# A change to a kernel

A Trainium2 kernel in Tile for eight cores. Each change is traced through the code before it is run; then its result is given, and at the end why.

## The inputs

From the reference program:

~~~python
kernel_name = 'mk_decoder_preln_d1_seqx_r2_f0b5b6'
~~~

The reference program's inputs, by name, type and shape, before any split over the cores:

~~~text
x: bfloat16 [2, 2048, 512]
ctx_1024: bfloat16 [2, 77, 512]
L0_attn_W_q: bfloat16 [512, 512]
L0_attn_W_k: bfloat16 [512, 512]
L0_attn_W_v: bfloat16 [512, 512]
L0_attn_W_o: bfloat16 [512, 512]
L0_ffn_weights: bfloat16 [512, 512]
L0_ffn_scale: bfloat16 [512]
L0_ffn_bias: bfloat16 [512]
~~~

## The kernel

This version passes the check below.

~~~python
import ml_dtypes
import numpy as np
import concourse.bass as bass
from concourse import mybir
B, S, D, H, DK, FC = 2, 2048, 512, 16, 32, 77
EPS = 1e-5
GELU_A = 0.044715
GELU_C = 1.5957691216057308
NPT = 22
def input_shard_spec():
    heads = (("core_b", "hbm"), None)
    return {
        "x": ("core_a", None, None),
        "ctx_1024": ("core_a", None, None),
        "L0_attn_W_q": heads,
        "L0_attn_W_k": heads,
        "L0_attn_W_v": heads,
    }
def _tables():
    inv = 1.0 / 10000.0 ** (np.arange(0, DK, 2, dtype=np.float32) / DK)
    ang = np.arange(S, dtype=np.float32)[None, :] * inv[:, None].astype(np.float32)
    cos = np.repeat(np.cos(ang), 2, axis=0)
    sin = np.repeat(np.sin(ang), 2, axis=0)
    sin[0::2] *= -1.0
    t = np.stack([np.tile(cos, (4, 1)), np.tile(sin, (4, 1))], axis=1)
    t = t.reshape(128, 2, 4, 512).transpose(2, 0, 1, 3)
    return np.ascontiguousarray(t).astype(np.float16)
class Clock:
    LAT = 0.2
    def __init__(self):
        self.t = {"pe": 0.0, "act": 0.0, "dve": 0.0, "pool": 0.0}
        self.mode = None
    def op(self, eng, cost, ready=0.0):
        start = max(self.t[eng], ready + self.LAT)
        self.t[eng] = start + cost
        return self.t[eng]
    def pe(self, cols, mode, ready=0.0):
        start = max(self.t["pe"] + (0.11 if mode != self.mode else 0.0), ready + self.LAT)
        self.mode = mode
        self.t["pe"] = start + cols / 1950.0
        return self.t["pe"]
def kernel(tc, ins, outs):
    nc = tc.nc
    bf, f32, f16 = mybir.dt.bfloat16, mybir.dt.float32, mybir.dt.float16
    AF, ALU, ET = mybir.ActivationFunctionType, mybir.AluOpType, mybir.EngineType
    x, ctx = ins["x"], ins["ctx_1024"]
    out = outs[0]
    group = [list(range(8))]
    ck = Clock()
    rope_d = nc.inline_tensor(_tables(), name="rope_tables")
    cst = np.zeros((128, 256), np.float32)
    cst[:, :128] = np.eye(128)
    cst[np.arange(128), 128 + (np.arange(128) ^ 1)] = 1.0
    cst_d = nc.inline_tensor(cst.astype(ml_dtypes.bfloat16), name="const_mats")
    pid_pe = nc.tensor.partition_id()
    pid_sp = nc.sync.partition_id()
    slot0 = nc.tensor.snap((pid_pe // 4) * 4)
    tok0 = nc.sync.snap((pid_sp % 4) * 128)
    with (
        tc.manual_schedule(engines={ET.PE, ET.Activation, ET.DVE, ET.Pool, ET.SP}),
        tc.sbuf_pool(name="const", bufs=1) as cp,
        tc.sbuf_pool(name="xin", bufs=2) as xp,
        tc.sbuf_pool(name="work", bufs=2) as wp,
        tc.sbuf_pool(name="once", bufs=1) as w1,
        tc.sbuf_pool(name="pt", bufs=NPT) as pp,
        tc.psum_pool(name="sps", bufs=2) as sps,
        tc.psum_pool(name="ops", bufs=1) as ops,
        tc.psum_pool(name="mps", bufs=2) as mps,
    ):
        V_, A_, G_, T_ = nc.vector, nc.scalar, nc.gpsimd, nc.tensor
        xg = [cp.tile([128, 4, 512], bf, name=f"xg{grp}") for grp in range(4)]
        rope = [cp.tile([128, 2, 512], f16, name=f"rope{grp}") for grp in range(4)]
        cmat = cp.tile([128, 256], bf, name="cmat")
        ident, pswap = cmat[:, 0:128], cmat[:, 128:256]
        for n in range(4):
            nc.sync.dma_start(out=xg[0][:, n, :], in_=x[0, n * 128 : (n + 1) * 128, :])
        wraw = {}
        A_.dma_start(out=cmat[:], in_=cst_d[:, :])
        for nm in ("q", "k", "v"):
            wraw[nm] = cp.tile([128, 512], bf, name=f"w{nm}")
            A_.dma_start(out=wraw[nm][:], in_=ins[f"L0_attn_W_{nm}"][:, :])
        A_.dma_start(out=rope[0][:], in_=rope_d[0])
        A_.preload_act_table_set("natural_log_exp_and_others")
        for grp in range(1, 4):
            nc.sync.dma_start(
                out=xg[grp][:],
                in_=x[0, grp * 512 : (grp + 1) * 512, :].rearrange("(n p) d -> p n d", p=128),
            )
            nc.sync.dma_start(out=rope[grp][:], in_=rope_d[grp])
        wo_raw = cp.tile([128, 4, 512], bf, name="wo_raw")
        nc.sync.dma_start(out=wo_raw[:], in_=ins["L0_attn_W_o"][:, :].rearrange("(n p) d -> p n d", p=128))
        wf_raw = cp.tile([128, 4, 512], bf, name="wf_raw")
        nc.sync.dma_start(out=wf_raw[:], in_=ins["L0_ffn_weights"][:, :].rearrange("(n p) d -> p n d", p=128))
        ctx_sb = cp.tile([FC, 512], bf, name="ctx_sb")
        nc.sync.dma_start(out=ctx_sb[:], in_=ctx[0, :, :])
        fscale = cp.tile([128, 4], bf, name="fscale")
        with nc.allow_non_contiguous_dma("small per-row scale"):
            nc.sync.dma_start(out=fscale[:], in_=ins["L0_ffn_scale"][:].rearrange("(n p) -> p n", p=128))
        biasb = cp.tile([128, 512], bf, name="biasb")
        nc.sync.dma_start(out=biasb[:], in_=ins["L0_ffn_bias"][:].unsqueeze(0).to_broadcast([128, 512]))
        xown = []
        for j in range(4):
            t = cp.tile([128, 512], bf, name=f"xown{j}")
            nc.sync.dma_start(out=t[:], in_=x[0, bass.ds(tok0 + j * 512, 128), :])
            xown.append(t)
        dummy = cp.tile([128, 512], bf, name="dummy")
        V_.memset(dummy[:], 0.5)
        epsc = cp.tile([128, 1], f32, name="epsc")
        V_.memset(epsc[:], EPS)
        ones = cp.tile([128, 32], bf, name="ones")
        V_.memset(ones[:], 1.0)
        neghalf = cp.tile([128, 4], f32, name="neghalf")
        G_.memset(neghalf[:], -0.5)
        masks, pads, zero1 = [], [], cp.tile([128, 1], f32, name="zero1")
        G_.memset(zero1[:], 0.0)
        for m in range(2):
            t = cp.tile([128, 1], f32, name=f"mask{m}")
            for r in range(4):
                G_.memset(t[32 * r : 32 * r + 32, :], 1.0 if r % 2 == m else 0.0)
            masks.append(t)
        for m in range(2):
            t = cp.tile([128, 1], f32, name=f"pad{m}")
            G_.memset(t[:], 0.0)
            for i in range(2):
                r = 64 * i + 32 * (1 - m)
                G_.memset(t[r : r + 1, :], 1.0)
            pads.append(t)
        def warm(n):
            w = mps.tile([128, 512], f32, name="m")
            for _ in range(n):
                T_.matmul(w[:], dummy[:, 0:128], dummy[:], start=True, stop=True)
        warm(6)
        xT = [cp.tile([128, 4, 512], bf, name=f"xT{grp}") for grp in range(4)]
        KZ = [[cp.tile([128, 512], bf, name=f"K{p}_{g}") for p in range(2)] for g in range(4)]
        QZ = [[cp.tile([128, 512], bf, name=f"Q{p}_{g}") for p in range(2)] for g in range(4)]
        V = [cp.tile([128, 4, 128], bf, name=f"V{grp}") for grp in range(4)]
        mv = [cp.tile([128, 4, 2], f32, name=f"mv{grp}") for grp in range(4)]
        nb = [cp.tile([128, 4], f32, name=f"nb{grp}") for grp in range(4)]
        rs = [cp.tile([128, 4], f32, name=f"rs{grp}") for grp in range(4)]
        def stats(grp, n):
            st = wp.tile([128, 6], f32, name="st")
            V_.bn_stats(st[:], xg[grp][:, n, :])
            V_.bn_aggr(mv[grp][:, n, :], st[:])
        def masked(eng, dst, src, m, is_k, sl=slice(0, 512)):
            eng.tensor_scalar(dst[:, sl], src, masks[m][:, 0:1], (pads[m] if is_k else zero1)[:, 0:1], ALU.mult, ALU.add)
        wT = {}
        def wtrans(nm):
            if nm == "v":
                ps = mps.tile([128, 4, 128], bf, name="m")
                for dt in range(4):
                    T_.transpose(ps[:, dt, :], wraw[nm][:, dt * 128 : (dt + 1) * 128], ident)
                t = cp.tile([128, 4, 128], bf, name="wTv")
            else:
                ps = sps.tile([128, 4, 256], f32, name="s")
                for dt in range(4):
                    T_.matmul(ps[:, dt, :], wraw[nm][:, dt * 128 : (dt + 1) * 128], cmat[:], start=True, stop=True)
                t = cp.tile([128, 4, 256], bf, name=f"wT{nm}")
            wT[nm] = t
            return ps, t
        def ln_exp(lo, hi):
            lv = wp.tile([128, 4], f32, name="lv")
            A_.activation(lv[:, lo:hi], mv[0][:, lo:hi, 1], AF.Ln, bias=epsc[:, 0:1])
            A_.activation(rs[0][:, lo:hi], lv[:, lo:hi], AF.Exp, scale=-0.5)
        xh = {}
        def normalise_x(eng, grp, n):
            t = wp.tile([128, 512], bf, name=f"xh{n % 2}")
            if eng is V_:
                V_.tensor_scalar(t[:], xg[grp][:, n, :], mv[grp][:, n, 0:1], rs[grp][:, n : n + 1], ALU.subtract, ALU.mult)
            else:
                G_.tensor_scalar(t[:], xg[grp][:, n, :], rs[grp][:, n : n + 1], nb[grp][:, n : n + 1], ALU.mult, ALU.add)
            xh[grp, n] = t
        def neg_mean_rstd(grp, lo, hi):
            G_.tensor_tensor(out=nb[grp][:, lo:hi], in0=mv[grp][:, lo:hi, 0], in1=rs[grp][:, lo:hi], op=ALU.mult)
            G_.tensor_scalar(nb[grp][:, lo:hi], nb[grp][:, lo:hi], -1.0, 0.0, ALU.mult, ALU.add)
        def xtrans(grp, n):
            ps = mps.tile([128, 4, 128], bf, name="m")
            for dt in range(4):
                T_.transpose(ps[:, dt, :], xh[grp, n][:, dt * 128 : (dt + 1) * 128], ident)
            return ps
        def evac_x(eng, ps, grp, n):
            dst = xT[grp][:, :, n * 128 : (n + 1) * 128]
            if eng is A_:
                A_.activation(dst, ps[:], AF.Copy)
            else:
                V_.tensor_copy(dst, ps[:])
        for n in range(4):
            stats(0, n)
        psq, tq = wtrans("q")
        psk, tk = wtrans("k")
        ln_exp(0, 2)
        A_.activation(tq[:], psq[:], AF.Copy)
        neg_mean_rstd(0, 1, 2)
        normalise_x(G_, 0, 1)
        normalise_x(V_, 0, 0)
        ln_exp(2, 4)
        A_.activation(tk[:], psk[:], AF.Copy)
        normalise_x(V_, 0, 2)
        normalise_x(V_, 0, 3)
        p = xtrans(0, 0)
        evac_x(V_, p, 0, 0)
        p = xtrans(0, 1)
        evac_x(V_, p, 0, 1)
        p = xtrans(0, 2)
        evac_x(A_, p, 0, 2)
        p = xtrans(0, 3)
        evac_x(V_, p, 0, 3)
        psv, tv = wtrans("v")
        A_.activation(tv[:], psv[:], AF.Copy)
        stats(1, 0)
        stats(1, 1)
        def rot0(nm, sl):
            res = []
            for half in range(2):
                t = ops.tile([128, 2, 512], f32, name="O") if nm == "k" and False else mps.tile([128, 512], f32, name="m")
                for dt in range(4):
                    T_.matmul(t[:, sl], wT[nm][:, dt, half * 128 : half * 128 + 128], xT[0][:, dt, sl], start=dt == 0, stop=dt == 3)
                r = wp.tile([128, 512], bf, name=f"t{half + 1}")
                V_.tensor_tensor(out=r[:, sl], in0=t[:, sl], in1=rope[0][:, half, sl], op=ALU.mult)
                res.append(r)
            return res
        full, k0, k1 = slice(0, 512), slice(0, 128), slice(128, 512)
        a, b = rot0("q", full)
        qf = wp.tile([128, 512], bf, name="qkf")
        V_.tensor_tensor(out=qf[:], in0=a[:], in1=b[:], op=ALU.add)
        masked(G_, QZ[0][1], qf[:], 1, False)
        A_.activation(QZ[0][0][:], qf[:], AF.Copy, scale=masks[0][:, 0:1])
        a, b = rot0("k", k0)
        kf = wp.tile([128, 512], bf, name="qkf")
        V_.tensor_tensor(out=kf[:, k0], in0=a[:, k0], in1=b[:, k0], op=ALU.add)
        masked(V_, KZ[0][0], kf[:, k0], 0, True, k0)
        masked(V_, KZ[0][1], kf[:, k0], 1, True, k0)
        a, b = rot0("k", k1)
        V_.tensor_tensor(out=kf[:, k1], in0=a[:, k1], in1=b[:, k1], op=ALU.add)
        masked(G_, KZ[0][0], kf[:, k1], 0, True, k1)
        masked(G_, KZ[0][1], kf[:, k1], 1, True, k1)
        ck.t.update(pe=0.0, act=0.0, dve=1.3, pool=2.2)
        k_ready = [2.2, 1e9, 1e9, 1e9]
        q_ready = [0.0, 1e9, 1e9, 1e9]
        v_ready = [1e9] * 4
        def rotary(nm, grp):
            p1 = mps.tile([128, 512], f32, name="m")
            for dt in range(4):
                T_.matmul(p1[:], wT[nm][:, dt, 0:128], xT[grp][:, dt, :], start=dt == 0, stop=dt == 3)
            e = ck.pe(2048, "f")
            ps = wp.tile([128, 512], bf, name="p1s")
            V_.tensor_copy(ps[:], p1[:])
            e = ck.op("dve", 0.6, e)
            t1 = wp.tile([128, 512], bf, name="t1")
            V_.tensor_tensor(out=t1[:], in0=ps[:], in1=rope[grp][:, 0, :], op=ALU.mult)
            ck.op("dve", 0.335, e)
            yield e, 512
            p2 = mps.tile([128, 512], f32, name="m")
            T_.matmul(p2[:], pswap, ps[:], start=True, stop=True)
            e = ck.pe(512, "f", e)
            t2 = wp.tile([128, 512], bf, name="t2")
            V_.tensor_tensor(out=t2[:], in0=p2[:], in1=rope[grp][:, 1, :], op=ALU.mult)
            e = ck.op("dve", 0.6, e)
            full = wp.tile([128, 512], bf, name="qkf")
            V_.tensor_tensor(out=full[:], in0=t1[:], in1=t2[:], op=ALU.add)
            e = ck.op("dve", 0.335, e)
            dst = (KZ if nm == "k" else QZ)[grp]
            for m in range(2):
                masked(G_, dst[m], full[:], m, nm == "k")
                e = ck.op("pool", 0.75, e)
            (k_ready if nm == "k" else q_ready)[grp] = e
        def v_part(grp):
            ps = mps.tile([128, 4, 128], f32, name="m")
            for n in range(4):
                if n == 2:
                    yield ck.t["pe"], 1024
                for dt in range(4):
                    T_.matmul(ps[:, n, :], xT[grp][:, dt, n * 128 : (n + 1) * 128], wT["v"][:, dt, :], start=dt == 0, stop=dt == 3)
                e = ck.pe(512, "f")
            V_.tensor_copy(V[grp][:], ps[:])
            v_ready[grp] = ck.op("dve", 0.6, e)
        def group_task(grp):
            for n in range(2 if grp == 1 else 0, 4):
                stats(grp, n)
                e = ck.op("dve", 0.68)
            ve = wp.tile([128, 4], f32, name="ve")
            G_.tensor_scalar(ve[:], mv[grp][:, :, 1], 1.0, EPS, ALU.mult, ALU.add)
            G_.tensor_tensor(out=rs[grp][:], in0=ve[:], in1=neghalf[:], op=ALU.pow)
            neg_mean_rstd(grp, 0, 4)
            e = ck.op("pool", 1.4, e)
            r = {}
            for n in range(4):
                eng = G_ if n % 2 else V_
                normalise_x(eng, grp, n)
                r[n] = ck.op("pool" if n % 2 else "dve", 0.75 if n % 2 else 0.33, e)
            for n in (0, 2, 1, 3):
                yield r[n], 512
                ps = xtrans(grp, n)
                e = ck.pe(512, "f", r[n])
                evac_x(V_, ps, grp, n)
                e = ck.op("dve", 0.335, e)
            yield e, 2048
            yield from rotary("k", grp)
            yield ck.t["pe"], 1024
            yield from v_part(grp)
        def v0_task():
            yield 0.0, 1024
            yield from v_part(0)
        def q_task(grp):
            yield 0.0, 2048
            yield from rotary("q", grp)
        late = {}
        def evac_t(dst, src, cols):
            V_.tensor_copy(dst, src)
            return ck.op("dve", 0.065 + cols * 0.52 / 1000)
        def wo_task():
            woT = cp.tile([128, 4, 512], bf, name="woT")
            for g in range(4):
                yield 0.0, 512
                ps = mps.tile([128, 4, 128], bf, name="m")
                for m in range(4):
                    T_.transpose(ps[:, m, :], wo_raw[:, m, g * 128 : (g + 1) * 128], ident)
                ck.pe(512, "f")
                evac_t(woT[:, g, :], ps[:].rearrange("p a b -> p (a b)"), 512)
            late["woT"] = woT
        def wf_task():
            sg = w1.tile([128, 4, 512], bf, name="sgn")
            fs = cp.tile([128, 4], f32, name="fs32")
            fn = cp.tile([128, 4], f32, name="fsn")
            V_.tensor_copy(fs[:], fscale[:])
            V_.tensor_scalar(fn[:], fs[:], -1.0, None, ALU.mult)
            V_.tensor_scalar(fs[:], fs[:], 2.0, None, ALU.mult)
            for n in range(4):
                V_.tensor_scalar(sg[:, n, :], wf_raw[:, n, :], 0.0, fs[:, n : n + 1], ALU.is_ge, ALU.mult)
                V_.tensor_scalar(sg[:, n, :], sg[:, n, :], fn[:, n : n + 1], None, ALU.add)
                e = ck.op("dve", 0.66)
            wfT = cp.tile([128, 4, 512], bf, name="wfT")
            for dt in range(4):
                yield e, 512
                ps = mps.tile([128, 4, 128], bf, name="m")
                for n in range(4):
                    T_.transpose(ps[:, n, :], sg[:, n, dt * 128 : (dt + 1) * 128], ident)
                ck.pe(512, "f")
                evac_t(wfT[:, dt, :], ps[:].rearrange("p a b -> p (a b)"), 512)
            late["wfT"] = wfT
        def ctx_task():
            yield 0.0, 512
            cT = cp.tile([128, 4, FC], bf, name="cT")
            ps = mps.tile([128, 4, 128], bf, name="m")
            for dt in range(4):
                T_.transpose(ps[:, dt, 0:FC], ctx_sb[:, dt * 128 : (dt + 1) * 128], ident[0:FC, 0:FC])
            ck.pe(512, "f")
            evac_t(cT[:], ps[:, :, 0:FC], 4 * FC)
            late["cT"] = cT
        def layer_norm(src, final):
            st = wp.tile([128, 6], f32, name="lst")
            V_.bn_stats(st[:], src[:])
            m = wp.tile([128, 2], f32, name="lmv")
            V_.bn_aggr(m[:], st[:])
            e = ck.op("dve", 0.68)
            r = wp.tile([128, 1], f32, name="lrs")
            if final:
                lv = wp.tile([128, 1], f32, name="llv")
                A_.activation(lv[:], m[:, 1:2], AF.Ln, bias=epsc[:, 0:1])
                A_.activation(r[:], lv[:], AF.Exp, scale=-0.5)
            else:
                ve = wp.tile([128, 1], f32, name="lve")
                G_.tensor_scalar(ve[:], m[:, 1:2], 1.0, EPS, ALU.mult, ALU.add)
                G_.tensor_tensor(out=r[:], in0=ve[:], in1=neghalf[:, 0:1], op=ALU.pow)
                e = ck.op("pool", 0.6, e)
            xn = wp.tile([128, 512], bf, name="lxn")
            V_.tensor_scalar(xn[:], src[:], m[:, 0:1], r[:, 0:1], ALU.subtract, ALU.mult)
            e = ck.op("dve", 0.33, e)
            yield e, 512
            ps = mps.tile([128, 4, 128], bf, name="m")
            for dt in range(4):
                T_.transpose(ps[:, dt, :], xn[:, dt * 128 : (dt + 1) * 128], ident)
            e = ck.pe(512, "f", e)
            xt = wp.tile([128, 4, 128], bf, name="lxt")
            V_.tensor_copy(xt[:], ps[:])
            e = ck.op("dve", 0.33, e)
            return xt, e
        def tail(j, rcv, ready, final=False):
            yield ready, 2048
            wo = mps.tile([128, 512], f32, name="m")
            for g in range(4):
                T_.matmul(wo[:], rcv[:, bass.ds(slot0 + g, 1), :], late["woT"][:, g, :], start=g == 0, stop=g == 3)
            e = ck.pe(2048, "f", ready)
            x1 = wp.tile([128, 512], bf, name="x1")
            V_.tensor_tensor(out=x1[:], in0=wo[:], in1=xown[j][:], op=ALU.add)
            ck.op("dve", 0.6, e)
            xt, e = yield from layer_norm(x1, final)
            yield e, 512
            hp = mps.tile([128, 128], f32, name="m")
            for dt in range(4):
                T_.matmul(hp[:FC, :], late["cT"][:, dt, :], xt[:, dt, :], start=dt == 0, stop=dt == 3)
            e = ck.pe(512, "f", e)
            h = wp.tile([128, 128], f32, name="h")
            V_.tensor_copy(h[:FC], hp[:FC])
            u = wp.tile([128, 128], f32, name="u")
            V_.tensor_tensor(out=u[:FC], in0=h[:FC], in1=h[:FC], op=ALU.mult)
            V_.scalar_tensor_tensor(out=u[:FC], in0=u[:FC], scalar=1.0 / GELU_A, in1=h[:FC], op0=ALU.add, op1=ALU.mult)
            e = ck.op("dve", 0.6, e)
            if not final:
                while ck.t["act"] < e and not state.get("drain"):
                    yield e, 0
            A_.activation(u[:FC], u[:FC], AF.Exp, scale=-GELU_C * GELU_A)
            e = ck.op("act", 0.2, e)
            V_.tensor_scalar(u[:FC], u[:FC], 1.0, None, ALU.add)
            V_.reciprocal(u[:FC], u[:FC])
            g = wp.tile([128, 128], bf, name="g")
            V_.tensor_tensor(out=g[:FC], in0=u[:FC], in1=h[:FC], op=ALU.mult)
            e = ck.op("dve", 1.2, e)
            yield e, 512
            op = mps.tile([128, 512], f32, name="m")
            T_.matmul(op[:], g[:FC, :], ctx_sb[:], start=True, stop=True)
            e = ck.pe(512, "f", e)
            x2 = wp.tile([128, 512], bf, name="x2")
            V_.tensor_tensor(out=x2[:], in0=op[:], in1=x1[:], op=ALU.add)
            ck.op("dve", 0.6, e)
            xt, e = yield from layer_norm(x2, final)
            yield e, 2048
            yp = mps.tile([128, 512], f32, name="m")
            for dt in range(4):
                T_.matmul(yp[:], xt[:, dt, :], late["wfT"][:, dt, :], start=dt == 0, stop=dt == 3)
            e = ck.pe(2048, "f", e)
            y = wp.tile([128, 512], bf, name="y")
            V_.tensor_tensor(out=y[:], in0=yp[:], in1=biasb[:], op=ALU.add)
            V_.tensor_scalar(y[:], y[:], 100.0, -100.0, ALU.min, ALU.max)
            yo = xp.tile([128, 512], bf, name="yo")
            V_.tensor_tensor(out=yo[:], in0=x2[:], in1=y[:], op=ALU.add)
            ck.op("dve", 1.2, e)
            ev = xp.tile([128, 8, 512], bf, name="ev")
            with tc.collective(replica_groups=group, shared_outs=[ev[:]], sems=1) as cc:
                cc.remote_dma_broadcast_einops(ev[:], yo[:], remote_sem=cc.sems[0], repeat="R p f -> S p R f")
                cc.wait_inc(cc.sems[0], 16, acquire=[ev[:]])
            for b in range(2):
                nc.sync.dma_start(
                    out=out[b, j * 512 : (j + 1) * 512, :].rearrange("(r p) f -> p r f", p=128), in_=ev[:, 4 * b : 4 * b + 4, :]
                )
        def normalise(j, o, e, final):
            r = w1.tile([128, 512], f32, name="rcp")
            snd = xp.tile([128, 8, 128], bf, name="snd")
            half = snd[:, 0:4, :].rearrange("p a b -> p (a b)")
            if not final:
                od = w1.tile([128, 2, 512], f32, name="od")
                V_.tensor_copy(od[:], o[:])
                e = ck.op("dve", 1.13, e)
                o = od
                V_.reciprocal(r[:], o[:, 1, :])
                ck.op("dve", 3.3)
            else:
                lr = w1.tile([128, 512], f32, name="lr")
                A_.activation(lr[:], o[:, 1, :], AF.Ln)
                A_.activation(r[:], lr[:], AF.Exp, scale=-1.0)
            V_.tensor_tensor(out=half, in0=o[:, 0, :], in1=r[:], op=ALU.mult)
            V_.tensor_copy(snd[:, 4:8, :], snd[:, 0:4, :])
            e = ck.op("dve", 0.95)
            rcv = xp.tile([128, 8, 128], bf, name="rcv")
            with tc.collective(replica_groups=group, shared_outs=[rcv[:]], sems=1) as cc:
                cc.remote_dma_broadcast_einops(rcv[:], snd[:], remote_sem=cc.sems[0], rearrange="R p S f -> S p R f")
                cc.wait_inc(cc.sems[0], 16, acquire=[rcv[:]])
            return rcv, e + 5.0
        tasks = [v0_task(), group_task(1), group_task(2), group_task(3), q_task(1), wo_task(), q_task(2), wf_task(), ctx_task(), q_task(3)]
        pending = {"want": None, "gen": None}
        Ptile, exp_end = {}, {}
        avq = []
        state = {"O": None, "o_free": 0.0}
        def task_head():
            while pending["want"] is None and tasks:
                g = tasks[0]
                try:
                    pending["want"] = next(g)
                except StopIteration:
                    tasks.pop(0)
            return pending["want"]
        def run_task():
            g = tasks[0]
            pending["want"] = None
            try:
                pending["want"] = next(g)
            except StopIteration:
                tasks.pop(0)
        def av_ready(j, kt):
            e = max(exp_end[j, kt, 0], exp_end[j, kt, 1], v_ready[kt // 4])
            return max(e, state["o_free"]) if kt == 0 else e
        def emit_av():
            j, kt = avq.pop(0)
            e = av_ready(j, kt)
            if kt == 0:
                state["O"] = ops.tile([128, 2, 512], f32, name="O")
            O = state["O"]
            kg, kn = kt // 4, kt % 4
            for which in range(2):
                for h in range(4):
                    lhsT = V[kg][:, kn, 32 * h : 32 * h + 32] if which == 0 else ones[:]
                    T_.matmul(
                        O[32 * h : 32 * h + 32, which, :], lhsT, Ptile[j, kt, h % 2][:, h // 2, :],
                        start=kt == 0, stop=kt == 15, tile_position=(0, 32 * h), skip_group_check=True,
                    )
                e2 = ck.pe(512, "c", e)
            if kt == 15:
                rcv, ready = normalise(j, O, e2, j == 3)
                state["o_free"] = ready - 5.0 - 0.95 - 3.3
                tasks.append(tail(j, rcv, ready, j == 3))
        def fill(limit):
            while True:
                now = ck.t["pe"]
                if now >= limit:
                    return
                h = task_head()
                if h and h[0] + ck.LAT <= now + 0.05 and now + h[1] / 1950.0 + 0.1 <= limit + 0.35:
                    run_task()
                    continue
                if avq and av_ready(*avq[0]) + ck.LAT <= now + 0.05 and now + 0.64 <= limit + 0.35:
                    emit_av()
                    continue
                nxt = [v for v in ([h[0]] if h else []) + ([av_ready(*avq[0])] if avq else []) if now < v + ck.LAT < limit]
                if not nxt:
                    return
                ck.t["pe"] = min(nxt) + ck.LAT
        hist = []
        for j in range(4):
            for kt in range(16):
                kg, kn = kt // 4, kt % 4
                for p in range(2):
                    need = max(k_ready[kg] if kt != 0 else 0.0, q_ready[j])
                    guard = 0
                    while need > ck.t["pe"] + 0.3 and guard < 400:
                        guard += 1
                        before = ck.t["pe"]
                        fill(max(before + 0.3, min(need, before + 1.0)))
                        need = max(k_ready[kg] if kt != 0 else 0.0, q_ready[j])
                        ck.t["pe"] = max(ck.t["pe"], before + 0.2)
                    s = sps.tile([128, 2, 512], f32, name="s")
                    for i in range(2):
                        r = 64 * i
                        T_.matmul(
                            s[:, i, :], KZ[kg][p][r : r + 64, kn * 128 : (kn + 1) * 128], QZ[j][p][r : r + 64, :],
                            start=True, stop=True, tile_position=(r, 0),
                        )
                    e = ck.pe(512, "r", hist[-2] if len(hist) > 1 else 0.0)
                    pt = pp.tile([128, 2, 512], bf, name="pt")
                    A_.activation(pt[:], s[:], AF.Exp, scale=DK ** -0.5)
                    e = ck.op("act", 0.904, e)
                    hist.append(e)
                    exp_end[j, kt, p] = e
                    Ptile[j, kt, p] = pt
                    if p == 1:
                        avq.append((j, kt))
                    while len(avq) > NPT // 2 - 2:
                        emit_av()
                    if j == 3 and kt == 15 and p == 1:
                        break
                    fill(hist[-2] + ck.LAT if len(hist) > 1 else ck.t["pe"])
        state["drain"] = True
        while len(avq) > 1:
            if av_ready(*avq[0]) <= ck.t["pe"] or not task_head():
                emit_av()
            else:
                run_task()
        while avq:
            emit_av()
        while task_head():
            run_task()
~~~

## The check

Each version is built for the chip and then run in the instruction-level simulator with its race detector on. The run must end, and the outputs must be finite and agree with the reference within bounds. A version can fail by a data race, a semaphore race, a deadlock, NaN or inf, wrong values, a read of memory that it has not written, or a refusal by the build. The simulator fills memory that was never written with NaN and refuses most reads of bytes that still belong to an earlier tile. Tile gives a tile its slot at its first write; tiles of one tag take their slots in the order in which the code first writes them, while other ready work may be reordered; a deadlock over slots is found when the kernel is built. The race detector takes semaphore waits and drains, with what follows from them, as order. Queue order serves between TensorE's matmuls and transposes, except in the row-tile case below; on another engine it does not order a compute instruction's write after an earlier compute instruction's read, whatever the distance. It also counts as data races, when nothing orders them, two engines on one PSUM bank and 32-partition quadrant, reads included; two matmuls from different row tiles of one tiling mode into one bank and quadrant; and two Pool instructions in which different Q7 cores both read or both write the same 16 partitions, the cores being counted from each operand's start partition. A wait on an engine's compute instruction covers its earlier compute instructions. Most reads of SBUF or PSUM bytes last written under another tensor's name are refused, padding included.

## Change 1, to the kernel above

~~~diff
--- before.py
+++ after.py
@@ -72,15 +72,18 @@
         rope = [cp.tile([128, 2, 512], f16, name=f"rope{grp}") for grp in range(4)]
         cmat = cp.tile([128, 256], bf, name="cmat")
         ident, pswap = cmat[:, 0:128], cmat[:, 128:256]
+        wraw = {nm: cp.tile([128, 512], bf, name=f"w{nm}") for nm in ("q", "k", "v")}
+        A_.preload_act_table_set("natural_log_exp_and_others")
+        def load_w(nm):
+            nc.sync.dma_start(out=wraw[nm][:], in_=ins[f"L0_attn_W_{nm}"][:, :])
         for n in range(4):
             nc.sync.dma_start(out=xg[0][:, n, :], in_=x[0, n * 128 : (n + 1) * 128, :])
-        wraw = {}
-        A_.dma_start(out=cmat[:], in_=cst_d[:, :])
-        for nm in ("q", "k", "v"):
-            wraw[nm] = cp.tile([128, 512], bf, name=f"w{nm}")
-            A_.dma_start(out=wraw[nm][:], in_=ins[f"L0_attn_W_{nm}"][:, :])
-        A_.dma_start(out=rope[0][:], in_=rope_d[0])
-        A_.preload_act_table_set("natural_log_exp_and_others")
+            if n == 0:
+                nc.sync.dma_start(out=cmat[:], in_=cst_d[:, :])
+        load_w("q")
+        load_w("k")
+        nc.sync.dma_start(out=rope[0][:], in_=rope_d[0])
+        load_w("v")
         for grp in range(1, 4):
             nc.sync.dma_start(
                 out=xg[grp][:],
@@ -125,11 +128,11 @@
                 r = 64 * i + 32 * (1 - m)
                 G_.memset(t[r : r + 1, :], 1.0)
             pads.append(t)
+        wtile = ops.tile([128, 2, 512], f32, name="O")
         def warm(n):
-            w = mps.tile([128, 512], f32, name="m")
             for _ in range(n):
-                T_.matmul(w[:], dummy[:, 0:128], dummy[:], start=True, stop=True)
-        warm(6)
+                T_.matmul(wtile[:, 0, :], dummy[:, 0:128], dummy[:], start=True, stop=True)
+        warm(8)
         xT = [cp.tile([128, 4, 512], bf, name=f"xT{grp}") for grp in range(4)]
         KZ = [[cp.tile([128, 512], bf, name=f"K{p}_{g}") for p in range(2)] for g in range(4)]
         QZ = [[cp.tile([128, 512], bf, name=f"Q{p}_{g}") for p in range(2)] for g in range(4)]
@@ -137,10 +140,12 @@
         mv = [cp.tile([128, 4, 2], f32, name=f"mv{grp}") for grp in range(4)]
         nb = [cp.tile([128, 4], f32, name=f"nb{grp}") for grp in range(4)]
         rs = [cp.tile([128, 4], f32, name=f"rs{grp}") for grp in range(4)]
-        def stats(grp, n):
-            st = wp.tile([128, 6], f32, name="st")
-            V_.bn_stats(st[:], xg[grp][:, n, :])
-            V_.bn_aggr(mv[grp][:, n, :], st[:])
+        def stats(grp, lo, hi):
+            st = wp.tile([128, 2, 6], f32, name="st")
+            for n in range(lo, hi):
+                V_.bn_stats(st[:, n - lo, :], xg[grp][:, n, :])
+            for n in range(lo, hi):
+                V_.bn_aggr(mv[grp][:, n, :], st[:, n - lo, :])
         def masked(eng, dst, src, m, is_k, sl=slice(0, 512)):
             eng.tensor_scalar(dst[:, sl], src, masks[m][:, 0:1], (pads[m] if is_k else zero1)[:, 0:1], ALU.mult, ALU.add)
         wT = {}
@@ -157,10 +162,10 @@
                 t = cp.tile([128, 4, 256], bf, name=f"wT{nm}")
             wT[nm] = t
             return ps, t
-        def ln_exp(lo, hi):
+        def ln_exp(grp, lo, hi):
             lv = wp.tile([128, 4], f32, name="lv")
-            A_.activation(lv[:, lo:hi], mv[0][:, lo:hi, 1], AF.Ln, bias=epsc[:, 0:1])
-            A_.activation(rs[0][:, lo:hi], lv[:, lo:hi], AF.Exp, scale=-0.5)
+            A_.activation(lv[:, lo:hi], mv[grp][:, lo:hi, 1], AF.Ln, bias=epsc[:, 0:1])
+            A_.activation(rs[grp][:, lo:hi], lv[:, lo:hi], AF.Exp, scale=-0.5)
         xh = {}
         def normalise_x(eng, grp, n):
             t = wp.tile([128, 512], bf, name=f"xh{n % 2}")
@@ -183,81 +188,100 @@
                 A_.activation(dst, ps[:], AF.Copy)
             else:
                 V_.tensor_copy(dst, ps[:])
-        for n in range(4):
-            stats(0, n)
+        stats(0, 0, 2)
+        stats(0, 2, 4)
         psq, tq = wtrans("q")
+        warm(2)
         psk, tk = wtrans("k")
-        ln_exp(0, 2)
-        A_.activation(tq[:], psq[:], AF.Copy)
+        warm(2)
+        ln_exp(0, 0, 2)
         neg_mean_rstd(0, 1, 2)
         normalise_x(G_, 0, 1)
         normalise_x(V_, 0, 0)
-        ln_exp(2, 4)
-        A_.activation(tk[:], psk[:], AF.Copy)
-        normalise_x(V_, 0, 2)
-        normalise_x(V_, 0, 3)
+        A_.activation(tq[:], psq[:], AF.Copy)
+        ln_exp(0, 2, 4)
+        neg_mean_rstd(0, 3, 4)
+        normalise_x(G_, 0, 3)
         p = xtrans(0, 0)
         evac_x(V_, p, 0, 0)
+        normalise_x(V_, 0, 2)
         p = xtrans(0, 1)
         evac_x(V_, p, 0, 1)
+        A_.activation(tk[:], psk[:], AF.Copy)
+        def rot0(nm, t, sl):
+            for half in range(2):
+                for dt in range(4):
+                    T_.matmul(t[:, half, sl], wT[nm][:, dt, half * 128 : half * 128 + 128], xT[0][:, dt, sl], start=dt == 0, stop=dt == 3)
+        def rope0(t, f, sl):
+            r = wp.tile([128, 2, 256], bf, name="tt")
+            V_.tensor_tensor(out=r[:], in0=t[:, :, sl], in1=rope[0][:, :, sl], op=ALU.mult)
+            V_.tensor_tensor(out=f[:, sl], in0=r[:, 0, :], in1=r[:, 1, :], op=ALU.add)
+        ha, hb = slice(0, 256), slice(256, 512)
+        qt = sps.tile([128, 2, 512], f32, name="s")
+        kt_ = sps.tile([128, 2, 512], f32, name="s")
+        qf = wp.tile([128, 512], bf, name="qkf")
+        kf = wp.tile([128, 512], bf, name="qkf")
+        warm(1)
+        rot0("q", qt, ha)
         p = xtrans(0, 2)
         evac_x(A_, p, 0, 2)
+        rope0(qt, qf, ha)
         p = xtrans(0, 3)
         evac_x(V_, p, 0, 3)
+        rot0("k", kt_, ha)
+        masked(G_, QZ[0][1], qf[:, ha], 1, False, ha)
+        A_.activation(QZ[0][0][:, ha], qf[:, ha], AF.Copy, scale=masks[0][:, 0:1])
+        rot0("q", qt, hb)
+        rope0(kt_, kf, ha)
+        masked(V_, KZ[0][0], kf[:, ha], 0, True, ha)
+        masked(V_, KZ[0][1], kf[:, ha], 1, True, ha)
+        rope0(qt, qf, hb)
+        masked(G_, QZ[0][1], qf[:, hb], 1, False, hb)
+        A_.activation(QZ[0][0][:, hb], qf[:, hb], AF.Copy, scale=masks[0][:, 0:1])
+        pk1 = mps.tile([128, 2, 256], f32, name="m")
+        for half in range(2):
+            for dt in range(4):
+                T_.matmul(pk1[:, half, :], wT["k"][:, dt, half * 128 : half * 128 + 128], xT[0][:, dt, hb], start=dt == 0, stop=dt == 3)
+        r = wp.tile([128, 2, 256], bf, name="tt")
+        V_.tensor_tensor(out=r[:], in0=pk1[:], in1=rope[0][:, :, hb], op=ALU.mult)
+        V_.tensor_tensor(out=kf[:, hb], in0=r[:, 0, :], in1=r[:, 1, :], op=ALU.add)
+        masked(G_, KZ[0][0], kf[:, hb], 0, True, hb)
+        masked(G_, KZ[0][1], kf[:, hb], 1, True, hb)
         psv, tv = wtrans("v")
-        A_.activation(tv[:], psv[:], AF.Copy)
-        stats(1, 0)
-        stats(1, 1)
-        def rot0(nm, sl):
-            res = []
-            for half in range(2):
-                t = ops.tile([128, 2, 512], f32, name="O") if nm == "k" and False else mps.tile([128, 512], f32, name="m")
-                for dt in range(4):
-                    T_.matmul(t[:, sl], wT[nm][:, dt, half * 128 : half * 128 + 128], xT[0][:, dt, sl], start=dt == 0, stop=dt == 3)
-                r = wp.tile([128, 512], bf, name=f"t{half + 1}")
-                V_.tensor_tensor(out=r[:, sl], in0=t[:, sl], in1=rope[0][:, half, sl], op=ALU.mult)
-                res.append(r)
-            return res
-        full, k0, k1 = slice(0, 512), slice(0, 128), slice(128, 512)
-        a, b = rot0("q", full)
-        qf = wp.tile([128, 512], bf, name="qkf")
-        V_.tensor_tensor(out=qf[:], in0=a[:], in1=b[:], op=ALU.add)
-        masked(G_, QZ[0][1], qf[:], 1, False)
-        A_.activation(QZ[0][0][:], qf[:], AF.Copy, scale=masks[0][:, 0:1])
-        a, b = rot0("k", k0)
-        kf = wp.tile([128, 512], bf, name="qkf")
-        V_.tensor_tensor(out=kf[:, k0], in0=a[:, k0], in1=b[:, k0], op=ALU.add)
-        masked(V_, KZ[0][0], kf[:, k0], 0, True, k0)
-        masked(V_, KZ[0][1], kf[:, k0], 1, True, k0)
-        a, b = rot0("k", k1)
-        V_.tensor_tensor(out=kf[:, k1], in0=a[:, k1], in1=b[:, k1], op=ALU.add)
-        masked(G_, KZ[0][0], kf[:, k1], 0, True, k1)
-        masked(G_, KZ[0][1], kf[:, k1], 1, True, k1)
-        ck.t.update(pe=0.0, act=0.0, dve=1.3, pool=2.2)
-        k_ready = [2.2, 1e9, 1e9, 1e9]
+        V_.tensor_copy(tv[:], psv[:])
+        stats(1, 0, 2)
+        stats(1, 2, 4)
+        ln_exp(1, 0, 4)
+        neg_mean_rstd(1, 0, 4)
+        s_ready = [1e9, 3.5, 1e9, 1e9]
+        xt_ready = [0.0, 1e9, 1e9, 1e9]
+        ck.t.update(pe=0.0, act=0.0, dve=3.3, pool=1.8)
+        k_ready = [0.0, 1e9, 1e9, 1e9]
         q_ready = [0.0, 1e9, 1e9, 1e9]
         v_ready = [1e9] * 4
         def rotary(nm, grp):
             p1 = mps.tile([128, 512], f32, name="m")
             for dt in range(4):
+                if dt == 2:
+                    yield 0.0, 1024
                 T_.matmul(p1[:], wT[nm][:, dt, 0:128], xT[grp][:, dt, :], start=dt == 0, stop=dt == 3)
-            e = ck.pe(2048, "f")
+                e = ck.pe(512, "f", xt_ready[grp])
             ps = wp.tile([128, 512], bf, name="p1s")
             V_.tensor_copy(ps[:], p1[:])
-            e = ck.op("dve", 0.6, e)
+            e = ck.op("dve", 0.65, e)
             t1 = wp.tile([128, 512], bf, name="t1")
             V_.tensor_tensor(out=t1[:], in0=ps[:], in1=rope[grp][:, 0, :], op=ALU.mult)
-            ck.op("dve", 0.335, e)
+            ck.op("dve", 0.4)
             yield e, 512
             p2 = mps.tile([128, 512], f32, name="m")
             T_.matmul(p2[:], pswap, ps[:], start=True, stop=True)
             e = ck.pe(512, "f", e)
             t2 = wp.tile([128, 512], bf, name="t2")
             V_.tensor_tensor(out=t2[:], in0=p2[:], in1=rope[grp][:, 1, :], op=ALU.mult)
-            e = ck.op("dve", 0.6, e)
+            e = ck.op("dve", 0.65, e)
             full = wp.tile([128, 512], bf, name="qkf")
             V_.tensor_tensor(out=full[:], in0=t1[:], in1=t2[:], op=ALU.add)
-            e = ck.op("dve", 0.335, e)
+            e = ck.op("dve", 0.45)
             dst = (KZ if nm == "k" else QZ)[grp]
             for m in range(2):
                 masked(G_, dst[m], full[:], m, nm == "k")
@@ -266,42 +290,48 @@
         def v_part(grp):
             ps = mps.tile([128, 4, 128], f32, name="m")
             for n in range(4):
-                if n == 2:
-                    yield ck.t["pe"], 1024
+                if n:
+                    yield 0.0, 512
                 for dt in range(4):
                     T_.matmul(ps[:, n, :], xT[grp][:, dt, n * 128 : (n + 1) * 128], wT["v"][:, dt, :], start=dt == 0, stop=dt == 3)
                 e = ck.pe(512, "f")
             V_.tensor_copy(V[grp][:], ps[:])
-            v_ready[grp] = ck.op("dve", 0.6, e)
-        def group_task(grp):
-            for n in range(2 if grp == 1 else 0, 4):
-                stats(grp, n)
-                e = ck.op("dve", 0.68)
+            v_ready[grp] = ck.op("dve", 0.65, e)
+        def group_stats(grp):
+            e = 0.0
+            for n in (0, 2):
+                stats(grp, n, n + 2)
+                e = ck.op("dve", 1.4)
             ve = wp.tile([128, 4], f32, name="ve")
             G_.tensor_scalar(ve[:], mv[grp][:, :, 1], 1.0, EPS, ALU.mult, ALU.add)
             G_.tensor_tensor(out=rs[grp][:], in0=ve[:], in1=neghalf[:], op=ALU.pow)
             neg_mean_rstd(grp, 0, 4)
-            e = ck.op("pool", 1.4, e)
+            s_ready[grp] = ck.op("pool", 1.7, e)
+        def group_task(grp):
             r = {}
+            yield s_ready[grp] - 1.0, 0
             for n in range(4):
                 eng = G_ if n % 2 else V_
                 normalise_x(eng, grp, n)
-                r[n] = ck.op("pool" if n % 2 else "dve", 0.75 if n % 2 else 0.33, e)
+                r[n] = ck.op("pool" if n % 2 else "dve", 0.75 if n % 2 else 0.35, s_ready[grp])
             for n in (0, 2, 1, 3):
                 yield r[n], 512
                 ps = xtrans(grp, n)
                 e = ck.pe(512, "f", r[n])
                 evac_x(V_, ps, grp, n)
-                e = ck.op("dve", 0.335, e)
-            yield e, 2048
+                e = ck.op("dve", 0.4, e)
+            xt_ready[grp] = e
+            if grp < 3:
+                group_stats(grp + 1)
+            yield e, 1024
             yield from rotary("k", grp)
-            yield ck.t["pe"], 1024
+            yield 0.0, 512
             yield from v_part(grp)
         def v0_task():
-            yield 0.0, 1024
+            yield 0.0, 512
             yield from v_part(0)
         def q_task(grp):
-            yield 0.0, 2048
+            yield 0.0, 1024
             yield from rotary("q", grp)
         late = {}
         def evac_t(dst, src, cols):
@@ -375,11 +405,13 @@
             e = ck.op("dve", 0.33, e)
             return xt, e
         def tail(j, rcv, ready, final=False):
-            yield ready, 2048
+            yield ready, 1024
             wo = mps.tile([128, 512], f32, name="m")
             for g in range(4):
+                if g == 2:
+                    yield 0.0, 1024
                 T_.matmul(wo[:], rcv[:, bass.ds(slot0 + g, 1), :], late["woT"][:, g, :], start=g == 0, stop=g == 3)
-            e = ck.pe(2048, "f", ready)
+                e = ck.pe(512, "f", ready)
             x1 = wp.tile([128, 512], bf, name="x1")
             V_.tensor_tensor(out=x1[:], in0=wo[:], in1=xown[j][:], op=ALU.add)
             ck.op("dve", 0.6, e)
@@ -413,11 +445,13 @@
             V_.tensor_tensor(out=x2[:], in0=op[:], in1=x1[:], op=ALU.add)
             ck.op("dve", 0.6, e)
             xt, e = yield from layer_norm(x2, final)
-            yield e, 2048
+            yield e, 1024
             yp = mps.tile([128, 512], f32, name="m")
             for dt in range(4):
+                if dt == 2:
+                    yield 0.0, 1024
                 T_.matmul(yp[:], xt[:, dt, :], late["wfT"][:, dt, :], start=dt == 0, stop=dt == 3)
-            e = ck.pe(2048, "f", e)
+                e = ck.pe(512, "f", e)
             y = wp.tile([128, 512], bf, name="y")
             V_.tensor_tensor(out=y[:], in0=yp[:], in1=biasb[:], op=ALU.add)
             V_.tensor_scalar(y[:], y[:], 100.0, -100.0, ALU.min, ALU.max)
@@ -456,25 +490,22 @@
                 cc.wait_inc(cc.sems[0], 16, acquire=[rcv[:]])
             return rcv, e + 5.0
         tasks = [v0_task(), group_task(1), group_task(2), group_task(3), q_task(1), wo_task(), q_task(2), wf_task(), ctx_task(), q_task(3)]
-        pending = {"want": None, "gen": None}
         Ptile, exp_end = {}, {}
         avq = []
         state = {"O": None, "o_free": 0.0}
-        def task_head():
-            while pending["want"] is None and tasks:
-                g = tasks[0]
-                try:
-                    pending["want"] = next(g)
-                except StopIteration:
-                    tasks.pop(0)
-            return pending["want"]
-        def run_task():
-            g = tasks[0]
-            pending["want"] = None
+        active = []
+        def heads():
+            while len(active) < 2 and tasks:
+                advance([tasks.pop(0), None], new=True)
+            return active
+        def advance(a, new=False):
             try:
-                pending["want"] = next(g)
+                a[1] = next(a[0])
+                if new:
+                    active.append(a)
             except StopIteration:
-                tasks.pop(0)
+                if not new:
+                    active.remove(a)
         def av_ready(j, kt):
             e = max(exp_end[j, kt, 0], exp_end[j, kt, 1], v_ready[kt // 4])
             return max(e, state["o_free"]) if kt == 0 else e
@@ -502,14 +533,15 @@
                 now = ck.t["pe"]
                 if now >= limit:
                     return
-                h = task_head()
-                if h and h[0] + ck.LAT <= now + 0.05 and now + h[1] / 1950.0 + 0.1 <= limit + 0.35:
-                    run_task()
+                hs = heads()
+                fit = [a for a in hs if a[1][0] + ck.LAT <= now + 0.05 and now + a[1][1] / 1950.0 + 0.1 <= limit + 0.35]
+                if fit:
+                    advance(fit[0])
                     continue
                 if avq and av_ready(*avq[0]) + ck.LAT <= now + 0.05 and now + 0.64 <= limit + 0.35:
                     emit_av()
                     continue
-                nxt = [v for v in ([h[0]] if h else []) + ([av_ready(*avq[0])] if avq else []) if now < v + ck.LAT < limit]
+                nxt = [v for v in [a[1][0] for a in hs] + ([av_ready(*avq[0])] if avq else []) if now < v + ck.LAT < limit]
                 if not nxt:
                     return
                 ck.t["pe"] = min(nxt) + ck.LAT
@@ -549,11 +581,12 @@
                     fill(hist[-2] + ck.LAT if len(hist) > 1 else ck.t["pe"])
         state["drain"] = True
         while len(avq) > 1:
-            if av_ready(*avq[0]) <= ck.t["pe"] or not task_head():
+            fit = [a for a in heads() if a[1][0] <= ck.t["pe"]]
+            if fit and av_ready(*avq[0]) > ck.t["pe"]:
+                advance(fit[0])
+            else:
                 emit_av()
-            else:
-                run_task()
         while avq:
             emit_av()
-        while task_head():
-            run_task()
+        while heads():
+            advance(min(heads(), key=lambda a: a[1][0]))
~~~

### Trace

1. Hunks in order.
- Loads: `wraw` tiles created up front; all weight, `cmat` and `rope[0]` loads move to the SP queue.
- Warm-up: `wtile` takes tag "O" (`ops`, one slot, two banks) in place of an "m" tile; `warm(8)`.
- `stats(grp, lo, hi)`, with `st` now [128,2,6]; `ln_exp` takes `grp`.
- Prologue: `qt`, `kt_` on tag "s" (two slots), `pk1` on "m", 256-column halves, new tag "tt", `rs[1]` from ACT, new lists `s_ready` and `xt_ready`.
- `rotary`, `v_part`, `tail`: yields while an "m" tile is open, in `rotary` and `tail` inside an accumulation group.
- `group_stats` split from `group_task`, which now opens with `yield s_ready[grp] - 1.0, 0`.
- The scheduler: `active`, `heads`, `advance` replace `pending`, `task_head`, `run_task`; `fill` and the drain follow.

2. Loads. `wraw["q"]` is written whole by its SP DMA before `wtrans("q")`; the same holds for k, v, `cmat` and `rope[0]`. The DMAs go to SBUF from DRAM, legal on SP. Closed by `load_w("q")`, `load_w("k")` and `load_w("v")`, which precede every use.

3. Does `wtile` block "O"? Its last write is `warm(1)`, before any `emit_av`. The first attention `O` tile follows on the same engine, and no other engine reads `wtile`. `O` starts with `start=kt == 0`. Closed.

4. Tag "s" in the prologue. `psq` takes slot 0 and `psk` slot 1 (4×256×4 = 4096 bytes, two banks each). `qt` needs the release by `A_.activation(tq[:], psq[:], AF.Copy)`, and `kt_` that by the `tk` copy. ACT meets `ln_exp(0,0,2)`, `tq`, `ln_exp(0,2,4)`, `tk`, then `evac_x(A_, p, 0, 2)`; none up to `tk` needs a PE result that itself waits for one of those copies. No cycle.

5. Does `rot0("q", qt, hb)` damage or race the `ha` half? Both halves of columns sit in one bank per `half`. The Trainium skill's PSUM page says `first_mm` clears bits and not data, and the `ha` group is complete by then, so its values stay. PE writing while DVE reads that bank would collide, but both accesses are in one tile and Tile orders same-bank pairs within a tensor. `pk1` holds 2×256 fp32, one bank; half 0 finishes before half 1 starts. Closed.

6. Do `stats` and the first normalisations read only written bytes? `st[:, n - lo, :]` is written for n = lo and lo+1 and then aggregated, so both slots are covered. `nb[0]` columns 1 and 3 are written before `normalise_x(G_, 0, 1)` and `normalise_x(G_, 0, 3)`. `qf` is written per half by `rope0` before its masked reads. `rs[1]` and `nb[1]` are written by `ln_exp(1, 0, 4)` and `neg_mean_rstd(1, 0, 4)`. Closed.

7. Can yields inside open "m" groups jam two slots? Each generator keeps at most one "m" tile open at a yield, and `len(active) < 2` caps generators at two. While v0 and group 1 coexist, v0 is `fit[0]`, with ready time 0.0 and cost 512, so it finishes first. Whether later pairs jam depends on slot choice; the next step decides whether such pairs run.

8. When does a stored ready time get refreshed? `advance` sets `a[1] = next(a[0])`; nothing else writes `a[1]`. The tuple from `yield s_ready[grp] - 1.0, 0` is evaluated once, when `heads` pops the task. Initially `s_ready = [1e9, 3.5, 1e9, 1e9]`. Group 1 gets 2.5. The question is whether group 2 is popped after `group_stats(2)` has set `s_ready[2]`.

9. First trips. j=0, kt=0, p=0: PE starts at 0.2 and ends at about 0.463; ACT ends at 0.463+0.2+0.904 = 1.566; `fill(ck.t["pe"])` returns. p=1: PE ends at 0.725, ACT at 2.470; `fill(1.766)`. `heads` makes active v0 (0.0, 512) and group 1 (2.5, 0). v0 runs at 0.725, and PE reaches 1.098, 1.360, 1.623. The fourth test is 1.623+0.263+0.1 ≤ 2.116, true, so PE reaches 1.886 and v0 ends. Group 1 could not move, since 2.5+0.2 exceeds now+0.05.

10. kt=1, p=0: PE ends at 2.259, `fill(2.67)`. `heads` has one active entry and pops group 2. `group_stats(2)` lies in group 1 after four `xtrans` steps, and group 1 still stands at its first yield. So `s_ready[2]` is 1e9 and group 2 stores (1e9 − 1.0, 0). Group 1 later sets `s_ready[2]`, but the stored tuple keeps its value.

11. Group 1 itself proceeds: `fit` selects it, then K[1] and V[1] are written; `k_ready[1]` is finite for kt=4. On its end `heads` pops group 3. Its `s_ready[3]` would be set by group 2's `group_stats(3)`, which has not run, so it too stores 1e9 − 1.0. Active is now two frozen entries, the cap of two is full, and `q_task(1)` onward cannot enter.

12. Middle trip, j=0, kt=8, p=0: kg=2, `need` = `k_ready[2]` = 1e9. The guard loop makes at most 400 passes, each with `fill(before + 1.0)` at most. `fit` fails on 1e9, and `nxt` demands `v + ck.LAT < limit`, also false. The PE clock stays in the hundreds of microseconds. Could a forced `emit_av` jump it to 1e9? That needs `len(avq) > 9`; before kt=8 at most eight entries (kt 0–7) exist, and they use V[0] and V[1], whose `v_ready` values are finite. So the clock does not jump.

13. After 400 passes the loop falls through: `while need > ck.t["pe"] + 0.3 and guard < 400`. The next line emits `T_.matmul(s[:, i, :], KZ[kg][p][r : r + 64, ...` with `KZ[2][0]`. Its only writer is `masked(G_, dst[m], ...)` in `rotary("k", 2)`, inside the frozen generator and not yet traced. A matmul therefore reads a tile with no write before it in the code. This depends on the Python clock alone, so every build meets it.

14. Remaining places: the drain's `min(heads(), ...)` would eventually run frozen tasks, but only after these reads. The `tail` splits keep their start and stop flags and arrive later still.

15. Weighing. The loads, the prologue banks and the "O" reuse close. The frozen ready time is certain and leads to K tiles of group 2 being read before any write, ahead of any effect on the outputs. The forecast is a refused read of unwritten memory; NaN would be the same fault seen later, and a build refusal is less likely.

Verdict before the run: it reads memory that it has not written, or goes out of bounds (chance of passing: 3 in 100).

### Result

The version read memory that it had not written, or went out of bounds.

~~~text
concourse.bass_interp.WorkerFailure: Worker process crashed during simulation: 1 (exit code 1), 2 (exit code 1), 3 (exit code 1), 4 (exit code 1), 5 (exit code 1), 6 (exit code 1), 7 (exit code 1), 8 (exit code 1)
Worker 1 raised RuntimeError: Attempt to read data for sbuf tensor K0_2_215 (id: 44) accessed memory that's uninitialized
(The other workers' errors are in this exception's `raised`, and on stderr.)
~~~

## Trying a fix

Steps 8, 10 and 13 already found this fault. The message's `K0_2_215` is the tile named `K0_2`, that is `KZ[2][0]`, first read at j=0, kt=8, p=0 while its writer stands behind the stored 1e9 − 1.0. The number 215 and id 44 are only labels.

~~~diff
--- before.py
+++ after.py
@@ -255,4 +255,5 @@
         neg_mean_rstd(1, 0, 4)
         s_ready = [1e9, 3.5, 1e9, 1e9]
+        gate = [[t - 1.0, 0] for t in s_ready]
         xt_ready = [0.0, 1e9, 1e9, 1e9]
         ck.t.update(pe=0.0, act=0.0, dve=3.3, pool=1.8)
@@ -308,7 +309,8 @@
             neg_mean_rstd(grp, 0, 4)
             s_ready[grp] = ck.op("pool", 1.7, e)
+            gate[grp][0] = s_ready[grp] - 1.0
         def group_task(grp):
             r = {}
-            yield s_ready[grp] - 1.0, 0
+            yield gate[grp]
             for n in range(4):
                 eng = G_ if n % 2 else V_
~~~

`advance` now stores the list `gate[grp]` itself, so `group_stats` changes the time that `fill` reads. Group 2 opens after group 1's four `xtrans`, group 3 after group 2's, and `q_task(1)` enters later. The new risk is two live generators with both "m" slots open inside accumulation groups. Each writes its next "m" tile only after evacuating its own, which is safe if any freed slot serves but jams if slots strictly rotate. The fix of the read itself is near certain. Chance of passing: 66 in 100.

The patched version passed the check.

The run confirms that the refused read is gone and that the two live generators did not jam tag "m"; the patched version was not run on a chip. The patch cures the fault: the K writes of groups 2 and 3 are now traced before their reads. It gives up no part of the change, adds no wait, and keeps the cap of two and the yields inside open groups.

## Why change 1 failed

The deciding rule is the check's refusal of unwritten reads, met through the code's Python order: a generator's writes exist only once it has been advanced past them. Before the change `run_task` took only `tasks[0]`, and each `group_task` computed its own statistics (the first two blocks of group 1 came from the prologue), so no task's yielded ready time depended on a task not yet advanced. A chip would be harmed too: the program itself multiplies K bytes that nothing has written yet.

The trace in hindsight. Steps 8 to 13 decided it. In step 12 the bound on `avq` holds, but "The PE clock stays in the hundreds of microseconds" is loose for this trip: once `avq` is empty, with both active entries frozen, `fill` returns at once and a pass adds only the 0.2 of `max(ck.t["pe"], before + 0.2)`, so 400 passes add about 80. That does not change the finding. Step 14 names the wrong place for the frozen tasks: at j=1, kt=1, p=1 `avq` holds ten entries, the forced `emit_av` of (0, 8) takes `v_ready[2]` = 1e9 and lifts the PE clock past 1e9, so `fill` runs the frozen tasks soon after, well before the drain. Its conclusion holds, since the reads of `KZ[2]` are still traced first. The first result settles step 15's doubt between NaN, a build refusal and a refused read. As for step 7's doubt about two open "m" groups, the patched version keeps those yields and the cap of two, and it passed.

To carry over. When a generator yields a ready time taken from a table that another task fills later, check whether the yielded value is ever re-evaluated, and whether a guarded wait falls through to a read of what that task was to write.
